# A change to a kernel

A Trainium2 kernel in Tile for eight cores. Each change is traced through the code before it is run; then its result is given, and at the end why.

## The inputs

From the reference program:

~~~python
kernel_name = 'mk_vit_tower_d1_tok_img1024_r4_4554fd'
~~~

The reference program's inputs, by name, type and shape, before any split over the cores:

~~~text
x: bfloat16 [16, 5, 128, 128]
L0_tok_W: bfloat16 [320, 256]
L0_tok_gamma: bfloat16 [256]
L0_attn_Wq: bfloat16 [256, 1024]
L0_attn_Wk: bfloat16 [256, 1024]
L0_attn_Wv: bfloat16 [256, 1024]
L0_attn_Wg: bfloat16 [256, 1024]
L0_attn_Wa: bfloat16 [256, 16]
L0_attn_ba: bfloat16 [16]
L0_attn_Wo: bfloat16 [1024, 256]
L0_attn_gn_w: bfloat16 [1024]
L0_attn_gn_b: bfloat16 [1024]
L0_ffn_w_router: bfloat16 [256, 8]
L0_ffn_w1: bfloat16 [8, 256, 1024]
L0_ffn_b1: bfloat16 [8, 1024]
L0_ffn_w2: bfloat16 [8, 1024, 256]
L0_ffn_b2: bfloat16 [8, 256]
~~~

## The kernel

This version passes the check below.

~~~python
import contextlib
import ml_dtypes
import numpy as np
from concourse import bass, mybir
AF = mybir.ActivationFunctionType
ALU = mybir.AluOpType
BF = mybir.dt.bfloat16
F32 = mybir.dt.float32
C = 112
def input_shard_spec():
    return {"x": (("core_a", "core_b", "hbm"), None, None, None)}
def kernel(tc, ins, outs):
    nc = tc.nc
    full = lambda a: a[tuple(slice(None) for _ in a.shape)]
    ins = {k: full(a) for k, a in ins.items()}
    out = full(outs[0])
    x = ins["x"]
    ii = np.arange(128)
    ident_np = np.eye(128, dtype=np.float32)
    bones_np = np.kron(np.eye(2, dtype=np.float32), np.full((64, 64), 1.0 / 128, np.float32))
    icol_np = (1 + ii[:, None]).astype(np.float32)
    mask_np = np.where(ii[:, None] > ii[None, :], np.float32(-1e30), np.float32(0.0))
    tri_np = (ii[:, None] <= ii[None, :]).astype(np.float32)
    iota_np = np.broadcast_to(1 + ii[None, :], (128, 128)).astype(np.float32)
    cf_d = nc.inline_tensor(np.concatenate([ident_np, bones_np, icol_np, np.kron(np.eye(16), np.ones((8, 1)))], axis=1).astype(np.float32), name="cst_f")
    cb_d = nc.inline_tensor(
        np.concatenate([ident_np, mask_np, mask_np, tri_np, iota_np, np.ones((128, 128), np.float32)], axis=1).astype(ml_dtypes.bfloat16),
        name="cst_b",
    )
    with (
        tc.manual_schedule(engines={mybir.EngineType.PE, mybir.EngineType.Activation, mybir.EngineType.DVE, mybir.EngineType.Pool, mybir.EngineType.SP}),
        tc.sbuf_pool(name="const", bufs=1) as cp,
        tc.sbuf_pool(name="wts", bufs=1) as wp,
        tc.sbuf_pool(name="act", bufs=1) as ap,
        tc.sbuf_pool(name="work", bufs=3) as wk,
        tc.tile_pool(name="dram", bufs=2, space=bass.MemoryType.DRAM) as dp,
        tc.psum_pool(name="psA", bufs=3) as psA,
        tc.psum_pool(name="psC", bufs=1) as psC,
        contextlib.ExitStack() as late,
    ):
        psB_cm = tc.psum_pool(name="psB", bufs=2)
        psB = psB_cm.__enter__()
        pd = {}
        def switch_psum():
            psB_cm.__exit__(None, None, None)
            pd["D"] = late.enter_context(tc.psum_pool(name="psD", bufs=2, reuse_waits="tile"))
        xt = ap.tile([80, 2, 2048], BF, name="xt", tag="th")
        wt = wp.tile([80, 4, 256], BF, name="wt")
        cb = cp.tile([128, 768], BF, name="cb")
        cf = cp.tile([128, 273], F32, name="cf")
        gam = cp.tile([128, 256], BF, name="gam")
        warm = cp.tile([128, 512], BF, name="warm")
        nc.vector.memset(warm[:], 0.0)
        engs = [nc.sync, nc.scalar]
        wsrc = ins["L0_tok_W"].rearrange("(ci j) d -> ci j d", j=8)
        def load_x(b, c, g, eng):
            src = x[b, c].rearrange("(hp i) w -> i hp w", i=8)
            dst = xt[g * 40 + c * 8 : g * 40 + c * 8 + 8, b].rearrange("p (hp w) -> p hp w", w=128)
            eng.dma_start(out=dst[:, :, 0 : 128 - g], in_=src[:, :, g:128])
        nc.gpsimd.dma_start(out=gam[:], in_=ins["L0_tok_gamma"].unsqueeze(0).to_broadcast([128, 256]))
        for g in range(2):
            nc.gpsimd.dma_start(out=wt[g * 40 : g * 40 + 40], in_=wsrc[:, g::2, :])
        for b in range(2):
            for c in range(5):
                for g in range(2):
                    load_x(b, c, g, nc.gpsimd if b == 1 and c == 4 else (nc.sync, nc.scalar)[g])
        nc.scalar.dma_start(out=cb[:], in_=cb_d[:, :])
        wa = wp.tile([128, 2, 32], BF, name="wa")
        nc.vector.memset(wa[:], 0.0)
        nc.sync.dma_start(out=wa[:, :, 0:16], in_=ins["L0_attn_Wa"].rearrange("(k p) n -> p k n", p=128))
        ba_p = cp.tile([1, 32], BF, name="ba_p")
        nc.vector.memset(ba_p[:], 0.0)
        nc.sync.dma_start(out=ba_p[:, 0:16], in_=ins["L0_attn_ba"].unsqueeze(0))
        nc.scalar.dma_start(out=cf[:], in_=cf_d[:, :])
        vec = cp.tile([80, 128], BF, name="vec")
        nc.scalar.dma_start(out=vec[0:64, :], in_=ins["L0_ffn_b1"].rearrange("e (m p) -> (e m) p", p=128))
        nc.scalar.dma_start(out=vec[64:72, :], in_=ins["L0_attn_gn_w"].rearrange("(m p) -> m p", p=128))
        nc.scalar.dma_start(out=vec[72:80, :], in_=ins["L0_attn_gn_b"].rearrange("(m p) -> m p", p=128))
        wr_b = cp.tile([128, 2, 8], BF, name="wr_b")
        nc.scalar.dma_start(out=wr_b[:], in_=ins["L0_ffn_w_router"].rearrange("(k p) n -> p k n", p=128))
        b2_b = cp.tile([8, 256], BF, name="b2_b")
        nc.scalar.dma_start(out=b2_b[:], in_=ins["L0_ffn_b2"][:, :])
        wq = {}
        for nm in ("Wq", "Wk", "Wv", "Wg"):
            wq[nm] = wp.tile([128, 2, 1024], BF, name="w_" + nm)
            nc.sync.dma_start(out=wq[nm][:], in_=ins["L0_attn_" + nm].rearrange("(k p) n -> p k n", p=128))
        wo = wp.tile([128, 8, 256], BF, name="wo")
        w1 = wp.tile([128, 8, 2, 1024], BF, name="w1")
        w2 = wp.tile([128, 8, 8, 256], BF, name="w2")
        def load_late():
            nc.sync.dma_start(out=wo[:], in_=ins["L0_attn_Wo"].rearrange("(m p) n -> p m n", p=128))
            for e in range(8):
                nc.sync.dma_start(out=w1[:, e], in_=ins["L0_ffn_w1"][e].rearrange("(k p) n -> p k n", p=128))
                nc.sync.dma_start(out=w2[:, e], in_=ins["L0_ffn_w2"][e].rearrange("(m p) n -> p m n", p=128))
        identf, bones, icol, hmask = cf[:, 0:128], cf[:, 128:256], cf[:, 256:257], cf[:, 257:273]
        identb, maskb, tri = cb[:, 0:128], cb[:, 128:384].rearrange("p (a c) -> p a c", a=2), cb[:, 384:512]
        iota, onesb = cb[:, 512 : 512 + C], cb[:, 640:768]
        nhalf = cp.tile([128, 8], F32, name="nhalf")
        nc.gpsimd.memset(nhalf[:], -0.5)
        LR = ap.tile([128, 2, 2, 256], BF, name="LR")
        pc6 = ap.tile([64, 8, 2, 256], BF, name="pc6", tag="oT")
        nc.vector.memset(pc6[:, 0:6], 1.0)
        nc.vector.memset(pc6[:, 6:8], 0.0)
        ones = cp.tile([64, 256], F32, name="ones")
        nc.vector.memset(ones[:], 1.0)
        gnw = cp.tile([128, 2, 8], F32, name="gnw")
        b1f = cp.tile([128, 8, 8], F32, name="b1f")
        wrf = cp.tile([128, 2, 8], F32, name="wrf")
        def prep_vec():
            vps = psA.tile([128, 80], BF, name="vps", tag="ps")
            nc.tensor.transpose(vps[:], vec[:], identb[0:80, 0:80])
            nc.vector.tensor_copy(b1f[:].rearrange("p e m -> p (e m)"), vps[:, 0:64])
            nc.vector.tensor_scalar_mul(gnw[:].rearrange("p a m -> p (a m)"), vps[:, 64:80], 0.5)
        h = ap.tile([128, 4, 256], F32, name="h")
        xnT = ap.tile([128, 2, 512], BF, name="xnT")
        qk = ap.tile([128, 8, 2, 512], BF, name="qk")
        v = ap.tile([128, 4, 1024], BF, name="v")
        th = ap.tile([128, 8, 512], BF, name="th")
        oT = ap.tile([128, 8, 512], BF, name="oT", tag="oT")
        D = [ap.tile([128, 16, 384], BF, name=f"D{b}") for b in range(2)]
        def rstd(dst, var):
            nc.gpsimd.tensor_tensor(dst, var, nhalf[:, 0:1], ALU.pow)
        def center_router():
            cps = psA.tile([128, 8], F32, name="cps", tag="ps")
            for k in range(2):
                nc.tensor.matmul(cps[:], onesb, wr_b[:, k, :], start=(k == 0), stop=(k == 1))
            for k in range(2):
                nc.vector.scalar_tensor_tensor(wrf[:, k, :], cps[:], -1.0 / 256, wr_b[:, k, :], ALU.mult, ALU.add)
        def warm_pe(n):
            wps = psC.tile([128, 512], F32, name="wmp", tag="acc")
            for _ in range(n):
                nc.tensor.matmul(wps[:], warm[:, 0:128], warm[:], start=True, stop=True)
        emb = {}
        def embed_mm(b):
            e2_ps = psB.tile([128, 2, 512], F32, name="e_ps", tag="psb")
            for i in range(2):
                for s in range(4):
                    nc.tensor.matmul(e2_ps[:, i, 0:256], xt[:, b, i * 1024 + 2 * s : i * 1024 + 2 * s + 1017 : 8], wt[:, s, :], start=(s == 0), stop=(s == 3))
            emb[b] = e2_ps
        def embed_st(b):
            st = wk.tile([128, 2, 6], F32, name="st", bufs=2)
            for i in range(2):
                nc.vector.bn_stats(st[:, i], emb[b][:, i, 0:256])
            emb[b] = emb[b], st
        def embed_front(b):
            e2_ps, st = emb[b]
            mv = wk.tile([128, 2, 2], F32, name="mv", bufs=2)
            ve = wk.tile([128, 2], F32, name="ve", bufs=2)
            us = []
            for i in range(2):
                nc.vector.bn_aggr(mv[:, i], st[:, i])
            for i in range(2):
                u = wk.tile([128, 256], F32, name="u", tag="u", bufs=4)
                us.append(u)
                nc.vector.scalar_tensor_tensor(u[:], e2_ps[:, i, 0:256], mv[:, i, 0:1], gam[:], ALU.subtract, ALU.mult)
            nc.vector.tensor_scalar_add(ve[:], mv[:, :, 1], 1e-5)
            st2 = wk.tile([128, 2, 6], F32, name="st2", bufs=2)
            mv2 = wk.tile([128, 2, 2], F32, name="mv2", bufs=2)
            w_ = wk.tile([128, 2], F32, name="w_", bufs=2)
            for i in range(2):
                nc.vector.bn_stats(st2[:, i], us[i][:])
            for i in range(2):
                nc.vector.bn_aggr(mv2[:, i], st2[:, i])
            nc.vector.scalar_tensor_tensor(w_[:], ve[:], 1e-5, mv2[:, :, 1], ALU.mult, ALU.add)
            r1 = wk.tile([128, 2], F32, name="r1", bufs=2)
            s2 = wk.tile([128, 2], F32, name="s2", bufs=2)
            nc.gpsimd.tensor_tensor(s2[:], w_[:], nhalf[:, 0:2], ALU.pow)
            nc.gpsimd.tensor_tensor(r1[:], ve[:], nhalf[:, 0:2], ALU.pow)
            emb[b] = us, mv2, s2, r1
        def embed_back(b):
            us, mv2, s2, r1 = emb[b]
            xns = []
            for i in range(2):
                xn = wk.tile([128, 256], BF, name="xn")
                xns.append(xn)
                nc.vector.tensor_scalar(xn[:], us[i][:], mv2[:, i, 0:1], s2[:, i : i + 1], ALU.subtract, ALU.mult)
            x_ps = psA.tile([128, 2, 2, 128], BF, name="x_ps", tag="ps")
            for i in range(2):
                for k in range(2):
                    nc.tensor.transpose(x_ps[:, k, i, :], xns[i][:, k * 128 : k * 128 + 128], identb)
            (nc.scalar.copy if b == 0 else nc.vector.tensor_copy)(xnT[:, :, b * 256 : b * 256 + 256], x_ps[:].rearrange("p k i c -> p k (i c)"))
            for i in range(2):
                nc.gpsimd.tensor_scalar_mul(h[:, 2 * b + i, :], us[i][:], r1[:, i : i + 1])
        def decay_prep():
            a_ps = psA.tile([64, 256], F32, name="a_ps", tag="ps")
            for b in range(2):
                for k in range(2):
                    nc.tensor.matmul(a_ps[32 * b : 32 * b + 32, :], wa[:, k, :], xnT[:, k, b * 256 : b * 256 + 256], start=(k == 0), stop=False)
                nc.tensor.matmul(a_ps[32 * b : 32 * b + 32, :], ba_p[:], cb[0:1, 640:768].unsqueeze(1).to_broadcast([1, 2, 128]), start=False, stop=True)
            sp = wk.tile([64, 256], F32, name="sp", bufs=1)
            nc.scalar.activation(sp[:], a_ps[:], AF.Softplus)
            return sp
        def decay_chain(sp):
            cum = wk.tile([64, 256], F32, name="cum", bufs=1)
            nc.vector.tensor_tensor_scan(cum[:], ones[:], sp[:], 0.0, ALU.mult, ALU.add)
            res = wk.tile([64, 256], F32, name="res", bufs=1)
            nc.vector.tensor_copy(pc6[:, 0, 0], cum[:])
            nc.vector.tensor_tensor(res[:], cum[:], pc6[:, 0, 0], ALU.subtract)
            nc.vector.tensor_copy(pc6[:, 1, 0], res[:])
            nc.vector.tensor_tensor(res[:], res[:], pc6[:, 1, 0], ALU.subtract)
            nc.vector.tensor_copy(pc6[:, 2, 0], res[:])
            nc.vector.tensor_scalar_mul(pc6[:, 3:6, 1], pc6[:, 0:3, 0], -1.0)
            scr = dp.tile([2, 16, 8, 2, 256], BF, name="scr")
            for b in range(2):
                nc.sync.dma_start(out=scr[b], in_=pc6[32 * b : 32 * b + 16])
                nc.sync.dma_start(out=LR[:, b].rearrange("p l x -> p (l x)"), in_=scr[b].rearrange("h k l x -> (h k) (l x)"))
        Lh = {}
        def l_build(b, i, eng):
            Lh[b, i] = wk.tile([128, 2, 256], BF, name="Lh", bufs=8)
            for j in range(2):
                eng.tensor_scalar_mul(Lh[b, i][:, j, :], LR[:, b, 0, :], hmask[:, 2 * i + j : 2 * i + j + 1])
        def qk_mm(b, mp):
            bs = slice(b * 256, b * 256 + 256)
            p = psB.tile([128, 2, 512], F32, name="qk_ps", tag="psb")
            for j in range(2):
                m = 2 * mp + j
                for i, nm in enumerate(("Wq", "Wk")):
                    for k in range(2):
                        nc.tensor.matmul(p[:, j, i * 256 : i * 256 + 256], wq[nm][:, k, m * 128 : m * 128 + 128], xnT[:, k, bs], start=(k == 0), stop=(k == 1))
            nc.scalar.activation(qk[:, 2 * mp : 2 * mp + 2, :, bs], p[:].rearrange("p j (i x) -> p j i x", i=2), AF.Silu)
        def v_mm(t, hf, eng=None):
            p = psA.tile([128, 512], F32, name="v_ps", tag="ps")
            for k in range(2):
                nc.tensor.matmul(p[:], xnT[:, k, t * 128 : t * 128 + 128], wq["Wv"][:, k, hf * 512 : hf * 512 + 512], start=(k == 0), stop=(k == 1))
            (nc.scalar.copy if eng else nc.vector.tensor_copy)(v[:, t, hf * 512 : hf * 512 + 512], p[:])
        def g_mm(b, m):
            bs = slice(b * 256, b * 256 + 256)
            p = psA.tile([128, 512], F32, name="g_ps", tag="ps")
            for k in range(2):
                nc.tensor.matmul(p[:, 0:256], wq["Wg"][:, k, m * 128 : m * 128 + 128], xnT[:, k, bs], start=(k == 0), stop=(k == 1))
            nc.scalar.activation(th[:, m, bs], p[:, 0:256], AF.Tanh, scale=0.5)
            if b == 0:
                nc.gpsimd.tensor_scalar_add(th[:, m, bs], th[:, m, bs], 1.0)
        def d_pair(b, i):
            dps = [psA.tile([128, 512], F32, name="dps", tag="ps") for _ in range(2)]
            for j in range(2):
                dg = dps[j][:].rearrange("p (a c) -> p a c", c=256)[:, :, 0:128]
                Lt, Rt = Lh[b, i][:, j], LR[:, b, 1]
                nc.tensor.matmul(dg, identb, maskb, start=True, stop=False, skip_group_check=True)
                nc.tensor.matmul(dps[j][:, 0:256], Lt[:, 0:128], Rt[:, 0:256], start=False, stop=False, skip_group_check=True)
                nc.tensor.matmul(dps[j][:, 256:384], Lt[:, 128:256], Rt[:, 128:256], start=False, stop=True, skip_group_check=True)
            for j in range(2):
                nc.scalar.activation(D[b][:, 2 * i + j, :], dps[j][:, 0:384], AF.Exp)
        ost = {}
        As, Sp = {}, {}
        def att_s0(b, m):
            bs = slice(b * 256, b * 256 + 256)
            if m == 0:
                ost[b] = wk.tile([128, 8, 6], F32, name="ost", bufs=2)
            if b == 0:
                sps2 = psB.tile([128, 2, 512], F32, name="sps", tag="psb")
                sps = [sps2[:, 0], sps2[:, 1], sps2]
            else:
                sps = [pd["D"].tile([128, 512], F32, name="sps1", tag="pse") for _ in range(2)]
            for hh in range(2):
                ps_ = slice(64 * hh, 64 * hh + 64)
                q_ = qk[ps_, m, 0, bs]
                k_ = qk[ps_, m, 1, bs]
                nc.tensor.matmul(sps[hh][:, 0:256], k_[:, 0:128], q_, start=True, stop=True)
                nc.tensor.matmul(sps[hh][:, 256:384], k_[:, 128:256], q_[:, 128:256], start=True, stop=True)
            As[b, m] = sps
        def att_s(b, m):
            att_s0(b, m)
            att_a(b, m)
        def att_a(b, m, hs=(0, 1)):
            if 0 in hs:
                Sp[b, m] = As[b, m]
                As[b, m] = wk.tile([128, 2, 384], BF, name="A", bufs=4)
            sps, A = Sp[b, m], As[b, m]
            if b == 0:
                nc.vector.tensor_tensor(A[:], sps[2][:, :, 0:384], D[b][:, 2 * m : 2 * m + 2, :], ALU.mult)
            else:
                for hh in hs:
                    nc.vector.tensor_tensor(A[:, hh], sps[hh][:, 0:384], D[b][:, 2 * m + hh, :], ALU.mult)
        def att_o(b, m, st=True):
            bs = slice(b * 256, b * 256 + 256)
            A = As[b, m]
            ops = (psC if b == 0 else psA).tile([128, 512], F32, name="ops", tag="acc" if b == 0 else "ps")
            for hh in range(2):
                hd = 2 * m + hh
                po = slice(64 * hh, 64 * hh + 64)
                nc.tensor.matmul(ops[po, 0:256], v[:, 2 * b, hd * 64 : hd * 64 + 64], A[:, hh, 0:256], start=True, stop=False, skip_group_check=True)
                nc.tensor.matmul(ops[po, 128:256], v[:, 2 * b + 1, hd * 64 : hd * 64 + 64], A[:, hh, 256:384], start=False, stop=True, skip_group_check=True)
            nc.scalar.copy(oT[:, m, bs], ops[:, 0:256])
            if st:
                att_t(b, m)
        def att_t(b, m):
            nc.vector.bn_stats(ost[b][:, m, :], oT[:, m, b * 256 : b * 256 + 256])
        gn_st = {}
        def gn_a(b, g):
            bs = slice(b * 256, b * 256 + 256)
            ms = slice(4 * g, 4 * g + 4)
            o3 = ost[b][:, ms].rearrange("p m (e s) -> p e m s", s=3)
            Y = wk.tile([128, 2, 4, 2], F32, name="Y", bufs=2)
            nc.vector.tensor_copy(Y[:, :, :, 0], o3[:, :, :, 1])
            msq = wk.tile([128, 2, 4], F32, name="msq", bufs=2)
            nc.vector.tensor_tensor(msq[:], o3[:, :, :, 1], o3[:, :, :, 1], ALU.mult)
            nc.vector.scalar_tensor_tensor(Y[:, :, :, 1], o3[:, :, :, 2], 1.0 / 128, msq[:], ALU.mult, ALU.add)
            gn_st[b, g] = Y
        def gn_b(b, g):
            Y = gn_st[b, g]
            gps = psA.tile([128, 4, 2], F32, name="gps", tag="ps")
            for e in range(2):
                nc.tensor.matmul(gps[:].rearrange("p m s -> p (m s)"), bones, Y[:, e].rearrange("p m s -> p (m s)"), start=(e == 0), stop=(e == 1))
            gm = wk.tile([128, 4, 2], F32, name="gm", bufs=2)
            nc.vector.tensor_copy(gm[:], gps[:])
            gv = wk.tile([128, 4], F32, name="gv", bufs=2)
            nc.vector.tensor_tensor(gv[:], gm[:, :, 0], gm[:, :, 0], ALU.mult)
            nc.vector.scalar_tensor_tensor(gv[:], gm[:, :, 1], 1e-5, gv[:], ALU.add, ALU.subtract)
            gr = wk.tile([128, 4], F32, name="gr", bufs=2)
            nc.gpsimd.tensor_tensor(gr[:], gv[:], nhalf[:, 0:4], ALU.pow)
            gn_st[b, g] = gm, gr
        def gn_c(b, g):
            ms = slice(4 * g, 4 * g + 4)
            gm, gr = gn_st[b, g]
            gs = wk.tile([128, 4], F32, name="gs", bufs=2)
            nc.vector.tensor_tensor(gs[:], gr[:], gnw[:, 0, ms], ALU.mult)
            gb = wk.tile([128, 4], F32, name="gb", bufs=2)
            nc.vector.tensor_tensor(gb[:], gm[:, :, 0], gs[:], ALU.mult)
            nc.vector.tensor_tensor(gb[:], gnw[:, 1, ms], gb[:], ALU.subtract)
            gn_st[b, g] = gs, gb
        def gn_m(b, g, i, act=False):
            bs = slice(b * 256, b * 256 + 256)
            gs, gb = gn_st[b, g]
            m = 4 * g + i
            on = wk.tile([128, 256], BF, name="on")
            if act:
                nc.scalar.activation(on[:], oT[:, m, bs], AF.Identity, bias=gb[:, i : i + 1], scale=gs[:, i : i + 1])
            else:
                nc.vector.tensor_scalar(on[:], oT[:, m, bs], gs[:, i : i + 1], gb[:, i : i + 1], ALU.mult, ALU.add)
            ons[b, m] = on
        def gn_g(b, g, i):
            bs = slice(b * 256, b * 256 + 256)
            m = 4 * g + i
            if b == 0:
                nc.vector.tensor_tensor(oT[:, m, bs], th[:, m, bs], ons[b, m][:], ALU.mult)
            else:
                nc.vector.scalar_tensor_tensor(oT[:, m, bs], th[:, m, bs], 1.0, ons[b, m][:], ALU.add, ALU.mult)
        ons = {}
        def gn_ms(b, g, r, acts=()):
            for i in r:
                gn_m(b, g, i, i in acts)
                if i - 1 in r:
                    gn_g(b, g, i - 1)
            gn_g(b, g, r[-1])
        x2 = ap.tile([128, 4, 256], BF, name="x2")
        wgt = ap.tile([128, 4, 8], BF, name="wgt")
        sel = ap.tile([128, 4, 8], BF, name="sel")
        pm = ap.tile([128, 4, 8], F32, name="pm")
        pmb = ap.tile([128, 4, 8], BF, name="pmb")
        rt = {}
        def router_wo(b, g):
            if g == 0:
                rt[b] = pd["D"].tile([128, 2, 256], F32, name="wo_ps", tag="psd" if b == 0 else "pse")
            p = rt[b]
            for m in range(4 * g, 4 * g + 4):
                for i in range(2):
                    t = 2 * b + i
                    nc.tensor.matmul(p[:, i], oT[:, m, t * 128 : t * 128 + 128], wo[:, m, :], start=(m == 0 and i == 0), stop=(m == 7), skip_group_check=True)
        rr = {}
        def r_a(b):
            p = rt[b]
            st = wk.tile([128, 2, 6], F32, name="st", bufs=2)
            xp = psA.tile([128, 2, 2, 128], F32, name="xp", tag="ps")
            for i in range(2):
                t = 2 * b + i
                nc.vector.tensor_tensor(h[:, t, :], p[:, i], h[:, t, :], ALU.add)
            for i in range(2):
                for k in range(2):
                    nc.tensor.transpose(xp[:, i, k, :], h[:, 2 * b + i, k * 128 : k * 128 + 128], identf)
            mv = wk.tile([128, 2, 2], F32, name="mv", bufs=2)
            ve = wk.tile([128, 2], F32, name="ve", bufs=2)
            xT0 = wk.tile([128, 2, 128], F32, name="xT0", bufs=1)
            xT1 = wk.tile([128, 2, 128], F32, name="xT1", bufs=1)
            nc.scalar.copy(xT0[:], xp[:, 0])
            for i in range(2):
                nc.vector.bn_stats(st[:, i], h[:, 2 * b + i, :])
            nc.vector.tensor_copy(xT1[:], xp[:, 1])
            for i in range(2):
                nc.vector.bn_aggr(mv[:, i], st[:, i])
            nc.vector.tensor_scalar_add(ve[:], mv[:, :, 1], 1e-5)
            r1 = wk.tile([128, 2], F32, name="r1", bufs=2)
            nc.gpsimd.tensor_tensor(r1[:], ve[:], nhalf[:, 0:2], ALU.pow)
            rr[b] = mv, r1, (xT0, xT1)
        def r_b(b):
            mv, r1, xTf = rr[b]
            lp = psA.tile([128, 2, 8], F32, name="lp", tag="ps")
            for i in range(2):
                for k in range(2):
                    nc.tensor.matmul(lp[:, i], xTf[i][:, k, :], wrf[:, k, :], start=(k == 0), stop=(k == 1))
            rr[b] = mv, r1, lp
        def r_c(b):
            mv, r1, lp = rr[b]
            ts = slice(2 * b, 2 * b + 2)
            lg = lp
            mx = wk.tile([128, 2, 8], F32, name="mx", bufs=1)
            for i in range(2):
                nc.vector.max(mx[:, i], lg[:, i])
            dd = wk.tile([128, 2, 8], F32, name="dd", bufs=1)
            nc.vector.tensor_tensor(dd[:], lg[:], mx[:, :, 0:1].to_broadcast([128, 2, 8]), ALU.subtract)
            nc.vector.memset(mx[:, :, 2:8], 3e38)
            rep = wk.tile([128, 2, 8], F32, name="rep", bufs=1)
            for i in range(2):
                nc.vector.match_replace(rep[:, i], mx[:, i], lg[:, i], 3.2e38)
            nc.vector.tensor_tensor(sel[:, ts, :], rep[:], lg[:], ALU.not_equal)
            nmr = wk.tile([128, 2], F32, name="nmr", bufs=1)
            nc.vector.scalar_tensor_tensor(nmr[:], mv[:, :, 0], -1.0, r1[:], ALU.mult, ALU.mult)
            nc.scalar.activation(x2[:, 2 * b, :], h[:, 2 * b, :], AF.Identity, bias=nmr[:, 0:1], scale=r1[:, 0:1])
            nc.gpsimd.tensor_scalar(x2[:, 2 * b + 1, :], h[:, 2 * b + 1, :], mv[:, 1, 0:1], r1[:, 1:2], ALU.subtract, ALU.mult)
            nc.vector.tensor_tensor(dd[:], dd[:], r1[:].unsqueeze(2).to_broadcast([128, 2, 8]), ALU.mult)
            tt = wk.tile([128, 2, 8], F32, name="tt", bufs=1)
            nc.scalar.activation(tt[:], dd[:], AF.Tanh, scale=0.5)
            rt[b] = tt
        def r_d(b):
            ts = slice(2 * b, 2 * b + 2)
            pp = psA.tile([128, 2, 8], F32, name="pp", tag="ps")
            nc.tensor.matmul(pp[:, 0], tri, sel[:, 2 * b, :], start=True, stop=True)
            nc.tensor.matmul(pp[:, 1], tri, sel[:, 2 * b + 1, :], start=True, stop=False)
            nc.tensor.matmul(pp[:, 1], onesb, sel[:, 2 * b, :], start=False, stop=True)
            nc.vector.tensor_tensor(pm[:, ts, :], pp[:], sel[:, ts, :], ALU.mult)
            P[b] = ap.tile([128, 2, 8, C], BF, name="P", tag=f"D{b}")
            ex_p(b, 0, nc.vector)
            for e in range(1, 8):
                ex_p(b, e, nc.vector if e == 1 else nc.gpsimd)
            nc.vector.tensor_copy(pmb[:, ts, :], pm[:, ts, :])
        def router_weights(b):
            ts = slice(2 * b, 2 * b + 2)
            tt = rt[b]
            dn = wk.tile([128, 2, 8], F32, name="dn", bufs=1)
            nc.vector.tensor_scalar(dn[:], tt[:], -1.0, 1.0, ALU.mult, ALU.add)
            nc.vector.reciprocal(dn[:], dn[:])
            ex = wk.tile([128, 2, 8], F32, name="ex", bufs=1)
            se = wk.tile([128, 2], F32, name="se", bufs=1)
            nc.vector.scalar_tensor_tensor(ex[:], tt[:], 1.0, dn[:], ALU.add, ALU.mult)
            nc.vector.tensor_reduce(se[:], ex[:], mybir.AxisListType.X, ALU.add)
            nc.vector.reciprocal(se[:], se[:])
            nc.vector.tensor_tensor(ex[:], ex[:], sel[:, ts, :], ALU.mult)
            nc.vector.tensor_tensor(wgt[:, ts, :], ex[:], se[:].unsqueeze(2).to_broadcast([128, 2, 8]), ALU.mult)
        P, PT, acc, wsl = {}, {}, {}, {}
        def dispatch(b):
            acc[b] = psC.tile([128, 512], F32, name="acc", tag="acc")[:].rearrange("p (t d) -> p t d", t=2)
            wps = psA.tile([8, 2, 128], BF, name="wps", tag="ps")
            for tt in range(2):
                nc.tensor.transpose(wps[:, tt], wgt[:, 2 * b + tt, :], identb)
            wT = wk.tile([8, 2, 128], BF, name="wT", bufs=2)
            nc.vector.tensor_copy(wT[:], wps[:])
            for tt in range(2):
                nc.tensor.matmul(acc[b][:, tt], wT[:, tt], b2_b[:], start=(tt == 0), stop=False, skip_group_check=True)
        def ex_p(b, e, eng):
            for tt in range(2):
                t = 2 * b + tt
                eng.tensor_scalar(P[b][:, tt, e, :], iota, pm[:, t, e : e + 1], None, ALU.is_equal)
        xg, hT = {}, {}
        def ex_pt(b, e2):
            pb = psA.tile([C, 2, 256], F32, name="pb", tag="ps")
            for j in range(2):
                for tt in range(2):
                    lw = pmb[:, 2 * b + tt, 2 * e2 + j : 2 * e2 + j + 1].to_broadcast([128, C])
                    nc.tensor.matmul(pb[:, j, tt * 128 : tt * 128 + 128], lw, identb, start=True, stop=True)
            PT[b, e2] = wk.tile([C, 2, 256], BF, name="PT", bufs=2)
            nc.vector.tensor_scalar(PT[b, e2][:], pb[:], icol[0:C], None, ALU.is_equal)
        def ex_gather(b, e, act=False):
            gp = psA.tile([128, 2, C], F32, name="gp", tag="ps")
            for k in range(2):
                for tt in range(2):
                    nc.tensor.matmul(gp[:, k], x2[:, 2 * b + tt, k * 128 : k * 128 + 128], P[b][:, tt, e, :], start=(tt == 0), stop=(tt == 1))
            xg[b, e] = wk.tile([128, 2, C], BF, name="xg")
            (nc.scalar.copy if act else nc.vector.tensor_copy)(xg[b, e][:], gp[:])
        def ex_w1(b, e, hf):
            hp = pd["D"].tile([128, 4, 128], F32, name="hp", tag="psd")
            if hf == 0:
                hT[b, e] = wk.tile([128, 8, C], BF, name="hT")
            for m in range(4):
                for k in range(2):
                    c0 = (4 * hf + m) * 128
                    nc.tensor.matmul(hp[:, m, 0:C], w1[:, e, k, c0 : c0 + 128], xg[b, e][:, k], start=(k == 0), stop=(k == 1))
            for m in range(4):
                nc.scalar.activation(hT[b, e][:, 4 * hf + m, :], hp[:, m, 0:C], AF.Gelu_apprx_tanh, bias=b1f[:, e, 4 * hf + m : 4 * hf + m + 1])
        ys = {}
        def ex_w2(b, e):
            yp = psA.tile([C, 512], F32, name="yp", tag="ps")
            for m in range(8):
                nc.tensor.matmul(yp[:, 0:256], hT[b, e][:, m, :], w2[:, e, m, :], start=(m == 0), stop=(m == 7))
            for tt in range(2):
                nc.tensor.matmul(yp[:, 256:257], P[b][:, tt, e, :], wgt[:, 2 * b + tt, e : e + 1], start=(tt == 0), stop=(tt == 1))
            ys[b, e] = wk.tile([C, 256], BF, name="y")
            nc.vector.tensor_scalar(ys[b, e][:], yp[:, 0:256], yp[:, 256:257], None, ALU.mult)
        def ex_scatter(b, e):
            for tt in range(2):
                nc.tensor.matmul(acc[b][:, tt], PT[b, e // 2][:, e % 2, tt * 128 : tt * 128 + 128], ys[b, e][:], start=False, stop=(e == 7), skip_group_check=True)
        def expert_step(b, i, hook=lambda s: None):
            if i < 8:
                if i < 7 and (b, i) != (0, 0):
                    ex_gather(b, i + 1, b == 0 and i < 4)
                ex_w1(b, i, 0)
                hook(0)
                ex_w1(b, i, 1)
            if i < 8 and i % 2 == 0:
                ex_pt(b, i // 2)
            if i >= 2:
                ex_scatter(b, i - 2)
            hook(1)
            if b == 1 and i == 0:
                router_weights(b)
            if 1 <= i <= 8:
                ex_w2(b, i - 1)
            if b == 1 and i == 1:
                dispatch(b)
            hook(2)
        ov = out.rearrange("b s d -> (b s) d").rearrange("(r t p) d -> p r t d", r=8, p=128)
        def finish(b):
            mine = ap.tile([128, 2, 256], BF, name=f"mine{b}")
            nc.vector.tensor_tensor(mine[:], acc[b], h[:, 2 * b : 2 * b + 2, :], ALU.add)
            every = ap.tile([128, 8, 512], BF, name=f"every{b}", tag="qk" if b == 0 else "v")
            with tc.collective(replica_groups=[list(range(8))], shared_outs=[every[:]], sems=1) as cc:
                (recv,) = cc.sems
                cc.remote_dma_broadcast_einops(every[:], mine[:].rearrange("p t d -> p (t d)"), remote_sem=recv, repeat="R p f -> S p R f")
                cc.wait_inc(recv, 16, acquire=[every[:]])
            ev = every[:].rearrange("p r (t d) -> p r t d", t=2)
            for tt in range(2):
                nc.sync.dma_start(out=ov[:, :, 2 * b + tt], in_=ev[:, :, tt])
        warm_pe(11)
        embed_mm(0)
        embed_st(0)
        warm_pe(5)
        embed_mm(1)
        embed_front(0)
        embed_st(1)
        warm_pe(4)
        embed_back(0)
        embed_front(1)
        warm_pe(2)
        qk_mm(0, 0)
        qk_mm(0, 1)
        embed_back(1)
        sp = decay_prep()
        for hf in range(2):
            v_mm(0, hf)
        qk_mm(0, 2)
        qk_mm(0, 3)
        decay_chain(sp)
        load_late()
        for hf in range(2):
            v_mm(1, hf)
        for m in range(4):
            qk_mm(1, m)
        center_router()
        prep_vec()
        for m in range(2):
            g_mm(0, m)
        for hf in range(2):
            v_mm(2, hf)
        for i in range(4):
            l_build(0, i, nc.vector)
        for i in range(10):
            if i < 8:
                if i in (0, 1):
                    g_mm(0, i + 2)
                d_pair(0, i)
            if i < 4:
                l_build(0, i + 4, nc.vector)
            if 1 <= i < 5:
                l_build(1, i - 1, nc.gpsimd)
            if i == 7:
                gn_b(0, 0)
            if 1 <= i < 9:
                att_s(0, i - 1)
            if i >= 6:
                g_mm(0, i - 2)
            if i == 8:
                d_pair(1, 0)
            if i >= 2:
                att_o(0, i - 2)
            if i == 5:
                gn_a(0, 0)
        switch_psum()
        gn_a(0, 1)
        gn_c(0, 0)
        gn_ms(0, 0, range(0, 2))
        d_pair(1, 1)
        gn_b(0, 1)
        l_build(1, 4, nc.gpsimd)
        l_build(1, 5, nc.gpsimd)
        gn_ms(0, 0, range(2, 4))
        d_pair(1, 2)
        d_pair(1, 3)
        l_build(1, 6, nc.vector)
        router_wo(0, 0)
        gn_c(0, 1)
        gn_ms(0, 1, range(0, 4), (1, 3))
        v_mm(3, 0, 1)
        v_mm(3, 1, 1)
        d_pair(1, 4)
        router_wo(0, 1)
        l_build(1, 7, nc.vector)
        g_mm(1, 0)
        r_a(0)
        d_pair(1, 5)
        r_b(0)
        r_c(0)
        d_pair(1, 6)
        r_d(0)
        att_s0(1, 0)
        d_pair(1, 7)
        att_a(1, 0)
        ex_gather(0, 0, True)
        router_weights(0)
        g_mm(1, 1)
        g_mm(1, 2)
        att_s(1, 1)
        ex_gather(0, 1, True)
        dispatch(0)
        def hook0(i):
            def f(s):
                if s == 0:
                    if i < 4:
                        att_o(1, 2 * i, False)
                    if i < 3:
                        att_s(1, 2 * i + 2)
                        att_t(1, 2 * i)
                    if i == 3:
                        att_t(1, 6)
                        gn_a(1, 0)
                    if i == 4:
                        gn_c(1, 0)
                        gn_ms(1, 0, range(0, 2))
                        gn_b(1, 1)
                        gn_ms(1, 0, range(2, 4))
                    if i == 5:
                        router_wo(1, 1)
                        r_a(1)
                    if i == 6:
                        r_c(1)
                if s == 1:
                    if i < 4:
                        att_o(1, 2 * i + 1, False)
                    if i < 3:
                        att_s(1, 2 * i + 3)
                    if i < 4:
                        att_t(1, 2 * i + 1)
                    if i < 2:
                        g_mm(1, 3 + 2 * i)
                        g_mm(1, 4 + 2 * i)
                    if i == 2:
                        g_mm(1, 7)
                    if i == 3:
                        gn_b(1, 0)
                        gn_a(1, 1)
                    if i == 4:
                        router_wo(1, 0)
                        gn_c(1, 1)
                        gn_ms(1, 1, range(0, 4))
                    if i == 5:
                        r_b(1)
                    if i == 6:
                        r_d(1)
            return f
        for i in range(7):
            expert_step(0, i, hook0(i))
        ex_gather(1, 0)
        expert_step(0, 7)
        expert_step(1, 0)
        expert_step(0, 8)
        expert_step(1, 1, lambda s: (expert_step(0, 9), finish(0)) if s == 1 else None)
        for i in range(2, 10):
            expert_step(1, i)
        finish(1)
~~~

## The check

Each version is built for the chip and then run in the instruction-level simulator with its race detector on. The run must end, and the outputs must be finite and agree with the reference within bounds. A version can fail by a data race, a semaphore race, a deadlock, NaN or inf, wrong values, a read of memory that it has not written, or a refusal by the build. The simulator fills memory that was never written with NaN and refuses most reads of bytes that still belong to an earlier tile. Tile gives a tile its slot at its first write; tiles of one tag take their slots in the order in which the code first writes them, while other ready work may be reordered; a deadlock over slots is found when the kernel is built.

## Change 1, to the kernel above

~~~diff
--- before.py
+++ after.py
@@ -358,13 +358,14 @@
                     t = 2 * b + i
                     nc.tensor.matmul(p[:, i], oT[:, m, t * 128 : t * 128 + 128], wo[:, m, :], start=(m == 0 and i == 0), stop=(m == 7), skip_group_check=True)
         rr = {}
+        def r_a0(b):
+            p = rt[b]
+            for i in range(2):
+                t = 2 * b + i
+                nc.vector.tensor_tensor(h[:, t, :], p[:, i], h[:, t, :], ALU.add)
         def r_a(b):
-            p = rt[b]
             st = wk.tile([128, 2, 6], F32, name="st", bufs=2)
             xp = psA.tile([128, 2, 2, 128], F32, name="xp", tag="ps")
-            for i in range(2):
-                t = 2 * b + i
-                nc.vector.tensor_tensor(h[:, t, :], p[:, i], h[:, t, :], ALU.add)
             for i in range(2):
                 for k in range(2):
                     nc.tensor.transpose(xp[:, i, k, :], h[:, 2 * b + i, k * 128 : k * 128 + 128], identf)
@@ -436,7 +437,7 @@
             nc.vector.reciprocal(se[:], se[:])
             nc.vector.tensor_tensor(ex[:], ex[:], sel[:, ts, :], ALU.mult)
             nc.vector.tensor_tensor(wgt[:, ts, :], ex[:], se[:].unsqueeze(2).to_broadcast([128, 2, 8]), ALU.mult)
-        P, PT, acc, wsl = {}, {}, {}, {}
+        P, PT, acc, wTs = {}, {}, {}, {}
         def dispatch(b):
             acc[b] = psC.tile([128, 512], F32, name="acc", tag="acc")[:].rearrange("p (t d) -> p t d", t=2)
             wps = psA.tile([8, 2, 128], BF, name="wps", tag="ps")
@@ -444,6 +445,9 @@
                 nc.tensor.transpose(wps[:, tt], wgt[:, 2 * b + tt, :], identb)
             wT = wk.tile([8, 2, 128], BF, name="wT", bufs=2)
             nc.vector.tensor_copy(wT[:], wps[:])
+            wTs[b] = wT
+        def dispatch2(b):
+            wT = wTs[b]
             for tt in range(2):
                 nc.tensor.matmul(acc[b][:, tt], wT[:, tt], b2_b[:], start=(tt == 0), stop=False, skip_group_check=True)
         def ex_p(b, e, eng):
@@ -506,6 +510,7 @@
                 ex_w2(b, i - 1)
             if b == 1 and i == 1:
                 dispatch(b)
+                dispatch2(b)
             hook(2)
         ov = out.rearrange("b s d -> (b s) d").rearrange("(r t p) d -> p r t d", r=8, p=128)
         def finish(b):
@@ -576,40 +581,44 @@
         switch_psum()
         gn_a(0, 1)
         gn_c(0, 0)
-        gn_ms(0, 0, range(0, 2))
         d_pair(1, 1)
+        gn_m(0, 0, 0, True)
+        gn_m(0, 0, 1)
         gn_b(0, 1)
         l_build(1, 4, nc.gpsimd)
         l_build(1, 5, nc.gpsimd)
-        gn_ms(0, 0, range(2, 4))
+        gn_g(0, 0, 1)
+        gn_g(0, 0, 0)
+        gn_m(0, 0, 2, True)
+        gn_m(0, 0, 3)
+        gn_g(0, 0, 3)
+        gn_g(0, 0, 2)
         d_pair(1, 2)
         d_pair(1, 3)
         l_build(1, 6, nc.vector)
         router_wo(0, 0)
         gn_c(0, 1)
         gn_ms(0, 1, range(0, 4), (1, 3))
-        v_mm(3, 0, 1)
-        v_mm(3, 1, 1)
         d_pair(1, 4)
         router_wo(0, 1)
         l_build(1, 7, nc.vector)
+        d_pair(1, 5)
+        r_a0(0)
+        d_pair(1, 6)
+        r_a(0)
+        d_pair(1, 7)
+        r_b(0)
+        v_mm(3, 0, 1)
+        r_c(0)
         g_mm(1, 0)
-        r_a(0)
-        d_pair(1, 5)
-        r_b(0)
-        r_c(0)
-        d_pair(1, 6)
         r_d(0)
         att_s0(1, 0)
-        d_pair(1, 7)
+        ex_gather(0, 0, True)
         att_a(1, 0)
-        ex_gather(0, 0, True)
+        ex_gather(0, 1, True)
+        att_s(1, 1)
+        v_mm(3, 1, 1)
         router_weights(0)
-        g_mm(1, 1)
-        g_mm(1, 2)
-        att_s(1, 1)
-        ex_gather(0, 1, True)
-        dispatch(0)
         def hook0(i):
             def f(s):
                 if s == 0:
@@ -619,16 +628,15 @@
                         att_s(1, 2 * i + 2)
                         att_t(1, 2 * i)
                     if i == 3:
-                        att_t(1, 6)
-                        gn_a(1, 0)
-                    if i == 4:
                         gn_c(1, 0)
                         gn_ms(1, 0, range(0, 2))
-                        gn_b(1, 1)
-                        gn_ms(1, 0, range(2, 4))
+                    if i == 4:
+                        router_wo(1, 0)
+                        gn_c(1, 1)
+                        gn_ms(1, 1, range(0, 4))
                     if i == 5:
                         router_wo(1, 1)
-                        r_a(1)
+                        r_a0(1)
                     if i == 6:
                         r_c(1)
                 if s == 1:
@@ -636,24 +644,36 @@
                         att_o(1, 2 * i + 1, False)
                     if i < 3:
                         att_s(1, 2 * i + 3)
+                    if i == 3:
+                        gn_ms(1, 0, range(2, 4))
+                        att_t(1, 6)
                     if i < 4:
                         att_t(1, 2 * i + 1)
+                    if i == 0:
+                        dispatch(0)
                     if i < 2:
-                        g_mm(1, 3 + 2 * i)
-                        g_mm(1, 4 + 2 * i)
+                        g_mm(1, 1 + 2 * i)
+                        g_mm(1, 2 + 2 * i)
                     if i == 2:
+                        g_mm(1, 5)
+                        gn_a(1, 0)
+                    if i == 3:
+                        g_mm(1, 6)
                         g_mm(1, 7)
+                        gn_a(1, 1)
+                    if i == 5:
+                        r_a(1)
+                    if i == 6:
+                        r_d(1)
+                if s == 2:
+                    if i == 1:
+                        dispatch2(0)
+                    if i == 2:
+                        gn_b(1, 0)
                     if i == 3:
-                        gn_b(1, 0)
-                        gn_a(1, 1)
-                    if i == 4:
-                        router_wo(1, 0)
-                        gn_c(1, 1)
-                        gn_ms(1, 1, range(0, 4))
+                        gn_b(1, 1)
                     if i == 5:
                         r_b(1)
-                    if i == 6:
-                        r_d(1)
             return f
         for i in range(7):
             expert_step(0, i, hook0(i))
~~~

### Trace

1. Hunks in diff order.
- `r_a` is split: `r_a0` holds the adds of `rt[b]` into `h`; `r_a` keeps stats, transposes and `xp` (tag `ps`).
- The name `wsl` becomes `wTs`.
- `dispatch` is split: `dispatch` keeps `wps`, `wT` and the creation of `acc[b]`; `dispatch2` holds the `b2_b` matmuls into `acc[b]` (psC tag `acc`, one slot).
- `expert_step(1,1)` calls both.
- Middle section: `gn_m`/`gn_g` of (0,0) are unrolled, with m=0 and m=2 on ScalarE; `d_pair(1,5..7)`, `v_mm(3,·)`, `g_mm(1,0)`, gathers and `router_weights(0)` are reordered.
- `hook0`: the group-norm, `g_mm`, `router_wo(1,0)`, `r_a` and `r_b` calls for b=1 move between stages, `dispatch(0)` and `dispatch2(0)` come in, and a stage `s == 2` gains content.

2. Names. Does `r_a` still use `p`? Its remaining lines use `h`, `xp`, `st`, `mv`, `ve`, `r1`, so `p` is not needed. `wsl` has no other use in the printed code. `wTs[b] = wT` is set in `dispatch` before `dispatch2` reads it: for b=0 at i=0 s=1 against i=1 s=2, for b=1 on adjacent lines.

3. Does `r_a0` still read the wo result, and not `tt`? `r_c` does `rt[b] = tt`. For b=0 the order is `router_wo(0,1)`, `r_a0(0)`, `r_a(0)`, `r_b(0)`, `r_c(0)`. For b=1 it is `router_wo(1,1)` then `r_a0(1)` at i=5 s=0, `r_a` s=1, `r_b` s=2, `r_c` at i=6 s=0, `r_d` s=1. `rt` is still the PSUM tile in both. Both transposes and `bn_stats` of `h` come after the add, so Tile's tracked dependency orders them.

4. Accumulator slot. `acc[0]` is first written in `dispatch2(0)`. The tag's earlier tiles are `wmp` and the `ops` of `att_o(0,·)`, all read by `nc.scalar.copy` before `switch_psum()`. The next user is `ex_scatter(0,0)` at i=2 (`if i >= 2`), while `dispatch2(0)` sits at the end of i=1, so the start matmul comes first. With `start=(tt == 0)` it clears the bits of the bank; the tt=1 half then overwrites where bits are clear, which is how the Trainium skill's PSUM page describes two groups of disjoint columns. `acc[1]` is written in `expert_step(1,1)` after hook s=1, which has run `expert_step(0,9)` and `finish(0)`, the last reader of `acc[0]`. The single slot is free by then.

5. psA, three slots: could a tile's last reader sit behind the third next tile's first write? Most `ps` tiles are evacuated inside the function that makes them. The exception is `lp`, made in `r_b` and read in `r_c`. For b=0 one tile, `v_ps` of `v_mm(3,0,1)`, lies between. For b=1, `r_b(1)` ends i=5; at i=6 `ex_gather(0,7)` makes one `gp`, then `r_c(1)` runs. At most two of three slots are held. `d_pair` takes two tiles and its ScalarE Exps follow directly; `r_a(0)` between `d_pair(1,6)` and `d_pair(1,7)` empties `xp` by two copies of its own. Every wait points to an instruction earlier in the code.

6. psD tags. `pse` has two slots. `att_s0(1,0)` takes both and `att_a(1,0)` reads them before `att_s(1,1)` needs them; only gathers lie between, and these use psA. The last `att_s(1,7)` is at i=2 s=1; `router_wo(1,0)` takes a `pse` slot at i=4 s=0. `psd`: `rt[0]` is released by `r_a0(0)`, and `hp` comes only in `expert_step(0,0)`. No cycle arises.

7. The `on` tag has the pool's three buffers. Sequence: on0 (ACT), on1 (DVE), then `gn_g(0,0,1)`, `gn_g(0,0,0)`, on2 (ACT), on3 (DVE), `gn_g` 3, `gn_g` 2. The fourth tile needs on0's slot, whose reader `gn_g(0,0,0)` is earlier on the same VectorE queue. on4 needs on1's slot, also read. `gn_m` with `act` passes `[128,1]` fp32 bias and scale, which ScalarE takes as per-partition pointers. `gn_c(0,0)` wrote `gs`, `gb` before.

8. Group norm for b=1, by trip. `att_t` fills `ost[1]`: m=0,1 at i=0; 2,3 at i=1; 4,5 at i=2; 6,7 at i=3 s=1. `gn_a(1,0)` at i=2 s=1 reads m 0..3, all present. `gn_b(1,0)` i=2 s=2, `gn_c(1,0)` i=3 s=0, `gn_ms` for 0,1 in s=0 and 2,3 in s=1. `gn_a(1,1)` comes after `att_t(1,6)` and `att_t(1,7)` in i=3 s=1; `gn_b(1,1)` s=2; `gn_c(1,1)` and `gn_ms(1,1)` at i=4 s=0. Is `gn_st[1,0]` still right at `gn_ms(1,0,2..4)`? Keys differ per g, and `gs`/`gb` have two buffers, with the next pair made only at i=4.

9. Does `router_wo(1,0)` at i=4 s=0 read gated columns? m 0..3 are gated by the end of i=3 s=1. `router_wo(1,1)` at i=5 reads m 4..7, gated at i=4. The m=0 start precedes all others.

10. `th` for b=1: `g_mm(1,0)` early; i=0 gives 1,2; i=1 gives 3,4; i=2 gives 5; i=3 gives 6,7. `gn_ms(1,0)` at i=3 needs 0..3; `gn_ms(1,1)` at i=4 needs 4..7. None is missing.

11. `v[:,3]`: `v_mm(3,0,1)` and `v_mm(3,1,1)` both precede `att_o(1,0)` in hook i=0. `Lh`: `l_build(1,7)` precedes `d_pair(1,7)`, and build order is unaltered. `D[1]` is complete before `att_a(1,0)`. `P[0]` in tag `D0` follows `att_a(0,7)`; `P[1]` in `D1` at i=6 follows `att_a(1,7)` at i=2.

12. `wgt`: `router_weights(0)` precedes `dispatch(0)` (i=0 s=1) and `ex_w2(0,0)` (i=1). Its `tt`, one buffer, is read before `r_c(1)` reuses the slot. `xT0`/`xT1`, also one buffer, are read by `r_b(0)` long before `r_a(1)`. `ex_gather(0,0)` and `(0,1)` follow `r_d(0)`, which writes `P` for those experts, and `r_c(0)`, which writes `x2`.

13. Weighing. All old calls reappear once, each value is made before its use in code order, and no slot waits on a later instruction. No manual semaphore changes; Tile generates the waits, same-bank pairs of two engines within a tile included. The riskiest new access is the late first write of `acc[0]` in `dispatch2(0)`, closed by `if i >= 2` before `ex_scatter` and the call at i=1 s=2. The forecast is a pass.

Verdict before the run: it passes the check (chance of passing: 91 in 100).

### Result

The version passed the check.

## Why change 1 passed

A near version deadlocked:

~~~text
concourse.bass_interp.DeadlockException: Deadlock detected!
Tile on_809 (needed by I-810, InstTensorScalarPtr from kernel.py::330) is waiting for a slot of tag 'on' (without tag= or offset=, a tile's tag is its name) of pool 'work' (bufs=3); all of that tag's slots are held by on_787, on_789, on_807.
If the tiles on a line above must be live at the same time, raise bufs= for their tag or give some of them another tag.
Core 0, ins I-811, InstTensorTensor from kernel.py::336 deadlocked waiting for instruction I-810, InstTensorScalarPtr from kernel.py::330 to start in instruction I-811
[cut]
~~~

From that version to this one:

~~~diff
--- before.py
+++ after.py
@@ -588,8 +588,10 @@
         l_build(1, 4, nc.gpsimd)
         l_build(1, 5, nc.gpsimd)
+        gn_g(0, 0, 1)
+        gn_g(0, 0, 0)
         gn_m(0, 0, 2, True)
         gn_m(0, 0, 3)
-        for i in range(4):
-            gn_g(0, 0, i)
+        gn_g(0, 0, 3)
+        gn_g(0, 0, 2)
         d_pair(1, 2)
         d_pair(1, 3)
@@ -607,7 +609,7 @@
         d_pair(1, 7)
         r_b(0)
+        v_mm(3, 0, 1)
+        r_c(0)
         g_mm(1, 0)
-        r_c(0)
-        g_mm(1, 1)
         r_d(0)
         att_s0(1, 0)
@@ -616,12 +618,9 @@
         ex_gather(0, 1, True)
         att_s(1, 1)
-        g_mm(1, 2)
+        v_mm(3, 1, 1)
         router_weights(0)
         def hook0(i):
             def f(s):
                 if s == 0:
-                    if i == 0:
-                        v_mm(3, 0)
-                        v_mm(3, 1)
                     if i < 4:
                         att_o(1, 2 * i, False)
@@ -654,10 +653,12 @@
                         dispatch(0)
                     if i < 2:
-                        g_mm(1, 3 + 2 * i)
-                        g_mm(1, 4 + 2 * i)
+                        g_mm(1, 1 + 2 * i)
+                        g_mm(1, 2 + 2 * i)
                     if i == 2:
-                        g_mm(1, 7)
+                        g_mm(1, 5)
                         gn_a(1, 0)
                     if i == 3:
+                        g_mm(1, 6)
+                        g_mm(1, 7)
                         gn_a(1, 1)
                     if i == 5:
~~~

The near version broke on the slots of tag `on`. `on = wk.tile([128, 256], BF, name="on")` has no bufs of its own, so the pool's `bufs=3` applies. A slot is freed only after `gn_g` has read its tile.

The near version wrote four tiles, by `gn_m(0, 0, 0, True)`, `gn_m(0, 0, 1)`, `gn_m(0, 0, 2, True)` and `gn_m(0, 0, 3)`, before `for i in range(4): gn_g(0, 0, i)`. Its message shows three held (on_787, on_789, on_807) while I-810, the write of on_809, wants a fourth. I-810 is an InstTensorScalarPtr from the VectorE arm of `gn_m`, so likely `gn_m(0, 0, 3)`. I-811, an InstTensorTensor and likely `gn_g(0, 0, 0)`, waits for I-810 to start. The read that would free a slot thus stands behind the write that needs it.

In this version `gn_g(0, 0, 1)` and `gn_g(0, 0, 0)` come before `gn_m(0, 0, 2, True)`. In code order two tiles are then already read, and at most two are live at once; even if ScalarE writes on2 early, it takes the third slot, and both reads stand ahead of the write of on3 on VectorE. In the passing kernel `gn_ms` interleaved each `gn_g` with the next `gn_m`, which also kept two live. The three slots come from the code and the message; that a slot is released only after every access to its tile is Tile's rule, which the held slots in the message fit.

The trace in hindsight. The forecast was right. Step 7 decided it: it counted three buffers and found the reader earlier on VectorE. Step 13 ranked `acc[0]` as riskiest, though the near run broke on `on`.

Step 4 is false in "all read by `nc.scalar.copy`": the `wmp` tile of `warm_pe` has no reader; only the `ops` tiles are copied. The conclusion stands, since nothing later waits on a read of `wmp`.

Step 7 is false in "The fourth tile needs on0's slot": both on0 and on1 are read ahead of the write of on3 on the VectorE queue, and the message shows a tile waiting for any slot of its tag, so either slot serves.

The pass settles that the `ps`, `pse` and `acc` slots build without a cycle. Nothing has been run on a chip.

To carry over. When interleaved write and read calls on a rotating tag are unrolled and regrouped, count the tiles written before the first reader in code order against the tag's `bufs`, and see whether that reader is queued behind the write that needs its slot.
